# A change to a kernel

A Trainium2 kernel in Tile for eight cores. Each change is traced through the code before it is run; then its result is given, and at the end why.

## The inputs

From the reference program:

~~~python
kernel_name = 'mk_seq_postln_d1_jaxref_r8_65ff3b'
~~~

The reference program's inputs, by name, type and shape, before any split over the cores:

~~~text
L0_attn_hidden_states: bfloat16 [2, 1024, 128]
L0_attn_Wq: bfloat16 [128, 128]
L0_attn_bq: bfloat16 [128]
L0_attn_Wk: bfloat16 [128, 128]
L0_attn_bk: bfloat16 [128]
L0_attn_Wv: bfloat16 [128, 128]
L0_attn_bv: bfloat16 [128]
L0_ffn_ln1_g: bfloat16 [128]
L0_ffn_ln1_b: bfloat16 [128]
L0_ffn_ln2_g: bfloat16 [128]
L0_ffn_ln2_b: bfloat16 [128]
L0_ffn_wq: bfloat16 [128, 128]
L0_ffn_bq: bfloat16 [128]
L0_ffn_wk: bfloat16 [128, 128]
L0_ffn_bk: bfloat16 [128]
L0_ffn_wv: bfloat16 [128, 128]
L0_ffn_bv: bfloat16 [128]
L0_ffn_wo: bfloat16 [128, 128]
L0_ffn_bo: bfloat16 [128]
L0_ffn_gate_w: bfloat16 [128, 8]
L0_ffn_gate_b: bfloat16 [8]
L0_ffn_w1: bfloat16 [8, 128, 512]
L0_ffn_b1: bfloat16 [8, 512]
L0_ffn_w2: bfloat16 [8, 512, 128]
L0_ffn_b2: bfloat16 [8, 128]
~~~

## The kernel

This version passes the check below.

~~~python
import contextlib
import math
import concourse.bass as bass
from concourse import mybir
BF = mybir.dt.bfloat16
F16 = mybir.dt.float16
F32 = mybir.dt.float32
U32 = mybir.dt.uint32
ACT = mybir.ActivationFunctionType
OP = mybir.AluOpType
AX = mybir.AxisListType
ENG = mybir.EngineType
EPS = 1e-5
SCALE = 1.0 / math.sqrt(8.0)
SHIFT2 = 50.0
FW = 128
ACT_E = (1, 3, 5, 7)
def input_shard_spec():
    return {"L0_attn_hidden_states": ("core_a", None, None)}
def kernel(tc, ins, outs):
    nc = tc.nc
    A = lambda n: ins["L0_attn_" + n]
    Fn = lambda n: ins["L0_ffn_" + n]
    x2 = A("hidden_states")[0, :, :]
    out = outs[0]
    AD = F16
    with (
        tc.sbuf_pool(name="const", bufs=1) as cp,
        tc.sbuf_pool(name="work", bufs=2) as wp,
        tc.sbuf_pool(name="pbuf", bufs=4) as pp,
        tc.psum_pool(name="psO", bufs=2) as psO,
        tc.psum_pool(name="psM", bufs=2) as psM,
        tc.manual_schedule(engines={ENG.PE, ENG.Activation, ENG.SP, ENG.Pool, ENG.DVE}),
    ):
        spool = contextlib.ExitStack()
        psS = spool.enter_context(tc.psum_pool(name="psS", bufs=2))
        every = [cp.tile([128, 8, 128], AD, name=f"every{t}") for t in range(2)]
        fin_all = [cp.tile([128, 8, FW], BF, name=f"fin{t}") for t in range(2)]
        mine = [cp.tile([128, 128], AD, name=f"mine{t}") for t in range(2)]
        fin = [cp.tile([128, FW], BF, name=f"fmine{t}") for t in range(2)]
        xg = cp.tile([128, 8, 128], BF, name="xg")
        xsrc = x2.rearrange("(p c) f -> p c f", c=8)
        wqkv = cp.tile([128, 3, 128], BF, name="wqkv")
        colb = cp.tile([128, 9], BF, name="colb")
        col = lambda i, ap: nc.sync.dma_start(out=colb[:, i : i + 1], in_=ap[:].unsqueeze(1))
        nc.scalar.dma_start(out=wqkv[:, 1, :], in_=A("Wk")[:, :])
        nc.sync.dma_start(out=xg[:, 0:4, :], in_=xsrc[:, 0:4, :])
        nc.scalar.dma_start(out=wqkv[:, 0, :], in_=A("Wq")[:, :])
        nc.sync.dma_start(out=xg[:, 4:8, :], in_=xsrc[:, 4:8, :])
        nc.scalar.dma_start(out=wqkv[:, 2, :], in_=A("Wv")[:, :])
        nc.scalar.preload_act_table_set("natural_log_exp_and_others")
        col(0, A("bq"))
        col(1, A("bk"))
        pid = nc.partition_id()
        j4 = pid % 4
        b4 = (pid // 4) * 4
        xb = cp.tile([128, 2, 128], BF, name="xb")
        nc.sync.dma_start(out=xb[:, 0, :], in_=x2[bass.ds(j4 * 192 + 128, 128), :])
        bvb = cp.tile([128, 128], BF, name="bvb")
        nc.sync.dma_start(out=bvb[:], in_=A("bv")[:].unsqueeze(0).broadcast_to([128, 128]))
        nc.sync.dma_start(out=xb[0:64, 1, :], in_=x2[bass.ds(j4 * 192 + 256, 64), :])
        for g, base in enumerate((0, 960, 64, 896)):
            nc.sync.dma_start(
                out=xb[64 + 16 * g : 80 + 16 * g, 1, :],
                in_=x2[base : base + 64, :].rearrange("(p c) f -> p c f", c=4)[:, bass.ds(j4, 1), :],
            )
        col(2, Fn("ln1_g"))
        col(3, Fn("ln1_b"))
        w2x = cp.tile([128, 4, 128], BF, name="w2x")
        nc.sync.dma_start(out=w2x[:, 0, :], in_=Fn("wq")[:, :])
        col(4, Fn("bq"))
        nc.sync.dma_start(out=w2x[:, 1, :], in_=Fn("wk")[:, :])
        col(5, Fn("bk"))
        nc.sync.dma_start(out=w2x[:, 2, :], in_=Fn("wv")[:, :])
        nc.sync.dma_start(out=w2x[:, 3, :], in_=Fn("wo")[:, :])
        col(8, Fn("bv"))
        bob = cp.tile([128, 128], BF, name="bob")
        nc.sync.dma_start(out=bob[:], in_=Fn("bo")[:].unsqueeze(0).broadcast_to([128, 128]))
        col(6, Fn("ln2_g"))
        col(7, Fn("ln2_b"))
        gw = cp.tile([128, 8], BF, name="gw")
        nc.sync.dma_start(out=gw[:], in_=Fn("gate_w")[:, :])
        gb = cp.tile([128, 8], BF, name="gb")
        nc.sync.dma_start(out=gb[:], in_=Fn("gate_b")[:].unsqueeze(0).broadcast_to([128, 8]))
        b2s = cp.tile([8, 128], BF, name="b2s")
        nc.sync.dma_start(out=b2s[:], in_=Fn("b2")[:, :])
        vt = cp.tile([32, 128], BF, name="vt")
        nc.sync.dma_start(out=vt[:], in_=Fn("b1").rearrange("e (c f) -> (e c) f", f=128))
        w1s = cp.tile([128, 8, 512], BF, name="w1s")
        w2s = cp.tile([128, 32, 128], BF, name="w2s")
        def load_experts():
            nc.vector.tensor_copy(w1s[:, 0, 0:1], mine[1][:, 0:1])
            nc.sync.dma_start(out=w1s[:], in_=Fn("w1").rearrange("e h f -> h e f"))
            nc.vector.tensor_copy(w2s[:, 0, 0:1], mine[1][:, 0:1])
            nc.sync.dma_start(out=w2s[:], in_=Fn("w2").rearrange("e (c f) h -> f (e c) h", f=128))
        V1 = cp.tile([128, 11, 16, 9], BF, name="V1")
        V2 = cp.tile([128, 8, 16, 9], BF, name="V2")
        warm = cp.tile([128, 512], BF, name="warm")
        nc.vector.memset(warm[:], 0.0)
        nc.vector.memset(V1[:, :, :, 8:9], 1.0)
        nc.vector.memset(V1[0:64, 10, :, :], 0.0)
        nc.vector.memset(V2[:, :, :, 8:9], 1.0)
        ident = cp.tile([128, 128], BF, name="ident")
        nc.gpsimd.memset(ident[:], 1.0)
        nc.gpsimd.affine_select(
            out=ident[:], in_=ident[:], compare_op=OP.is_equal, fill=0.0, base=0,
            pattern=[[-1, 128]], channel_multiplier=1,
        )
        hm = cp.tile([128, 16], AD, name="hm")
        nc.gpsimd.memset(hm[:], 1.0)
        nc.gpsimd.affine_select(
            out=hm[:], in_=hm[:], compare_op=OP.is_ge, fill=0.0, base=0,
            pattern=[[-8, 16]], channel_multiplier=1,
        )
        nc.gpsimd.affine_select(
            out=hm[:], in_=hm[:], compare_op=OP.is_ge, fill=0.0, base=7,
            pattern=[[8, 16]], channel_multiplier=-1,
        )
        HM = cp.tile([128, 16, 128], AD, name="HM")
        for h in (0, 4, 8, 12):
            nc.vector.tensor_copy(HM[:, h : h + 4, :], hm[:, h : h + 4].unsqueeze(2).broadcast_to([128, 4, 128]))
        VEC = cp.tile([128, 9], F32, name="VEC")
        nc.gpsimd.tensor_copy(VEC[:, 0:2], colb[:, 0:2])
        bq1, bk1, g1, b1l, bq2, bk2, g2, b2l, _ = [VEC[:, i : i + 1] for i in range(9)]
        iota = cp.tile([128, 8], F32, name="iota")
        nc.gpsimd.iota(iota[:], pattern=[[1, 8]], base=0, channel_multiplier=0,
                       allow_small_or_imprecise_dtypes=True)
        ident16 = cp.tile([128, 128], AD, name="ident16")
        nc.gpsimd.tensor_copy(ident16[:], ident[:])
        mhalf = cp.tile([128, 1], F32, name="mhalf")
        nc.gpsimd.memset(mhalf[:], -0.5)
        WT = cp.tile([128, 3, 128], BF, name="WT")
        XT = cp.tile([128, 1088], BF, name="XT")
        KT = cp.tile([128, 1088], AD, name="KT")
        KC = cp.tile([128, 128], AD, name="KC")
        Qs = cp.tile([128, 256], AD, name="Qs")
        Qm = cp.tile([128, 2, 16, 128], AD, name="Qm")
        blk = lambda T: T[:, 64:1088].rearrange("p (b k) -> p b k", k=64)
        ptx = [psS.tile([128, 2048], BF, tag="S", name=f"ptx{i}") for i in range(2)]
        ptw = [psM.tile([128, 1024], BF, tag="m", name="ptwk"), psM.tile([128, 1024], BF, tag="m", name="ptwq")]
        pks = [psO.tile([128, 512], F32, tag="O", name=f"pk{i}") for i in range(2)]
        XTv = XT[:, 64:1088].rearrange("k (p c) -> k c p", c=8)
        pview = lambda i: ptx[i][:, 0:512].rearrange("k (c p) -> k c p", p=128)
        xtr = lambda c: nc.tensor.transpose(ptx[c // 4][:, c % 4 * 128 : (c % 4 + 1) * 128], xg[:, c, :], ident[:])
        pw = psO.tile([128, 512], F32, tag="O", name="pw")
        for _ in range(3):
            nc.tensor.matmul(pw[:], warm[:, 0:128], warm[:], start=True, stop=True)
        for c in range(4):
            xtr(c)
        nc.vector.tensor_copy(XTv[:, 0:4, :], pview(0))
        nc.tensor.transpose(ptw[0][:, 0:128], wqkv[:, 1, :], ident[:])
        nc.scalar.copy(WT[:, 1, :], ptw[0][:, 0:128])
        for c in range(4, 8):
            xtr(c)
        nc.scalar.copy(XTv[:, 4:8, :], pview(1))
        nc.tensor.transpose(ptw[1][:, 0:128], wqkv[:, 0, :], ident[:])
        nc.vector.tensor_copy(WT[:, 0, :], ptw[1][:, 0:128])
        for _ in range(2):
            nc.tensor.matmul(pw[:], warm[:, 0:128], warm[:], start=True, stop=True)
        def mask_heads(dst, q, h0, h1):
            nc.vector.tensor_tensor(
                out=dst[:, h0:h1, :], in0=q.unsqueeze(1).broadcast_to([128, h1 - h0, 128]), in1=HM[:, h0:h1, :],
                op=OP.mult,
            )
        pq = psM.tile([128, 512], F32, tag="m", name="pq")
        qwin = XT[:, bass.ds(j4 * 192 + 192, 192)]
        nc.tensor.matmul(pq[:, 0:192], WT[:, 0, :], qwin, start=True, stop=True)
        nc.vector.tensor_scalar(Qs[:, 0:192], pq[:, 0:192], bq1, None, op0=OP.add)
        pkc = psM.tile([128, 512], F32, tag="m", name="pkc")
        nc.tensor.matmul(pkc[:, 0:64], WT[:, 1, :], XT[:, 1024:1088], start=True, stop=True)
        nc.tensor.matmul(pkc[:, 64:128], WT[:, 1, :], XT[:, 64:128], start=True, stop=True)
        nc.scalar.activation(KC[:], pkc[:, 0:128], ACT.Identity, bias=bk1)
        for i in range(2):
            nc.tensor.matmul(pks[i][:], WT[:, 1, :], XT[:, 64 + i * 512 : i * 512 + 576], start=True, stop=True)
        nc.scalar.activation(KT[:, 64:576], pks[0][:], ACT.Identity, bias=bk1)
        for r in range(2):
            mask_heads(Qm[:, 0], Qs[:, 0:128], 4 * r, 4 * r + 4)
        nc.vector.tensor_scalar(KT[:, 576:1088], pks[1][:], bk1, None, op0=OP.add)
        mask_heads(Qm[:, 0], Qs[:, 0:128], 8, 16)
        nc.vector.tensor_copy(XT[:, 0:64], XT[:, 1024:1088])
        r4 = lambda ap: ap.rearrange("p (c h d) -> p c h d", h=16, d=8)
        win = lambda T, blk0: T[:, bass.ds(j4 * 192 + 128 + 64 * blk0, 128)]
        def key_cols(T, c):
            if c < 8:
                return T[:, c * 128 : c * 128 + 128]
            return win(T, {8: 0, 9: 2, 10: 3}[c])
        def vproj(chunks, s0, pool, tag):
            n = len(chunks)
            pv = pool.tile([128, 512], F32, tag=tag, name="pv")
            for i, c in enumerate(chunks):
                nc.tensor.matmul(pv[:, i * 128 : i * 128 + 128], key_cols(XT, c), WT[:, 2, :], start=True, stop=True)
            return pv
        def vA():
            ptv = psM.tile([128, 1024], BF, tag="m", name="ptwv")
            nc.tensor.transpose(ptv[:, 0:128], wqkv[:, 2, :], ident[:])
            nc.vector.tensor_copy(WT[:, 2, :], ptv[:, 0:128])
            pv = vproj([0, 8, 9], 0, psM, "m")
            nc.vector.tensor_copy(V1[:, 0, :, 0:8], pv[:, 0:128].rearrange("p (h d) -> p h d", d=8))
            nc.vector.tensor_copy(V1[:, 8:10, :, 0:8], r4(pv[:, 128:384]))
        def qB():
            pq = psM.tile([128, 512], F32, tag="m", name="pqg")
            for i, (lo, hi, st) in enumerate(((0, 16, 15), (1, 15, 13))):
                nc.tensor.matmul(
                    pq[:, i * 32 : i * 32 + 32], WT[:, 0, :],
                    blk(XT).rearrange("k b (p c) -> k b p c", c=4)[:, lo:hi:st, :, bass.ds(j4, 1)], start=True, stop=True,
                )
            nc.vector.tensor_scalar(Qs[:, 192:256], pq[:, 0:64], bq1, None, op0=OP.add)
            mask_heads(Qm[:, 1], Qs[:, 128:256], 0, 8)
            mask_heads(Qm[:, 1], Qs[:, 128:256], 8, 16)
        def vB(chunks):
            pv = vproj(chunks, 0, psM, "m")
            if chunks[-1] == 10:
                nc.vector.tensor_copy(V1[64:128, 10, :, 0:8], pv[64:128, 384:512].rearrange("p (h d) -> p h d", d=8))
                chunks = chunks[:-1]
            n = len(chunks)
            nc.vector.tensor_copy(V1[:, chunks[0] : chunks[0] + n, :, 0:8], r4(pv[:, 0 : n * 128]))
        xbv = cp.tile([128, 2, 128], F32, name="xbv")
        def resid():
            nc.gpsimd.tensor_tensor(
                out=xbv[:], in0=xb[:], in1=bvb[:].unsqueeze(1).broadcast_to([128, 2, 128]), op=OP.add
            )
        def vecs():
            nc.gpsimd.tensor_copy(VEC[:, 2:9], colb[:, 2:9])
        chk = cp.tile([128, 4, 16], F32, name="chk")
        okt = cp.tile([128, 4], F32, name="okt")
        with tc.collective(
            replica_groups=[list(range(8))],
            shared_outs=[every[0][:], every[1][:], fin_all[0][:], fin_all[1][:]],
            sems=4,
        ) as cc:
            class Job:
                def __init__(self, pair, Q, K, O, V, shift, fix, tot, sset):
                    self.pair, self.Q, self.K, self.O, self.V = pair, Q, K, O, V
                    self.shift, self.fix, self.tot, self.sset = shift, fix, tot, sset
                def S(self):
                    self.s = psS.tile([128, 1024], F32, tag="S", name="S")
                    self.pieces = []
                    for k, unit in enumerate(self.pair):
                        off = 512 * k
                        for (vc, q0, nq, hs) in unit:
                            n = len(hs) * nq
                            nc.tensor.matmul(
                                self.s[:, off : off + n], self.K(vc), self.Q(hs[0], len(hs), q0, nq),
                                start=True, stop=True,
                            )
                            self.pieces.append((off, nq, vc, q0, hs))
                            off += n
                        self.width = off
                def E(self):
                    self.p = pp.tile([128, 1024], BF, tag="P", name="P")
                    w = self.width
                    nc.scalar.activation(self.p[:, 0:w], self.s[:, 0:w], ACT.Exp, bias=self.shift, scale=SCALE)
                def F(self):
                    return any([self.fix(self.p, off, nq, vc, hs) for (off, nq, vc, q0, hs) in self.pieces])
                def PV(self):
                    O, sset = self.O(), self.sset
                    for (off, nq, vc, q0, hs) in self.pieces:
                        for a, h in enumerate(hs):
                            n = sset.get(h, 0) + nq
                            first = not sset
                            sset[h] = n
                            nc.tensor.matmul(
                                O[q0 : q0 + nq, h, :], self.p[:, off + a * nq : off + (a + 1) * nq], self.V(vc, h),
                                start=first, stop=(n == self.tot), skip_group_check=True,
                            )
            def s1_jobs(t):
                u = []
                hsr = [list(range(4 * r, 4 * r + 4)) for r in range(4)]
                if t == 0:
                    for c in (0, 8, 9):
                        u += [[(c, 0, 128, hs)] for hs in hsr]
                    u = u[0:2] + u[4:12] + u[2:4]
                else:
                    u += [[(0, 0, 128, hs)] for hs in hsr]
                    u += [[(9, 0, 64, hs), (10, 0, 64, hs)] for hs in hsr]
                    u += [[(c, 64, 32, hs) for c in (2, 3, 4, 5)] for hs in hsr]
                    u.append([(6, 64, 32, hs) for hs in hsr])
                    u += [[(1, 64, 48, hs), (7, 64, 64, hs)] for hs in hsr]
                    u = u[:8] + [x for r in range(4) for x in (u[8 + r], u[13 + r])] + [u[12]]
                return [u[i : i + 2] for i in range(0, len(u), 2)]
            def fixA(P, off, nq, vc, hs):
                v = P[:, off : off + 512].rearrange("p (h q) -> p h q", h=4)
                if vc == 8:
                    nc.gpsimd.memset(v[0:64, :, 64:128], 0.0)
                elif vc == 9:
                    nc.gpsimd.memset(v[64:128, :, 0:64], 0.0)
                return vc >= 8
            def fixB(P, off, nq, vc, hs):
                if vc == 7:
                    v = P[:, off : off + 256].rearrange("p (h q) -> p h q", h=4)
                    nc.gpsimd.memset(v[:, :, 32:48], 0.0)
                return vc == 7
            nofix = lambda *a: False
            def rstd(var, name, scale=None, act=False):
                rs = wp.tile([128, 1], F32, tag="rs" + name, name="rs")
                ve = wp.tile([128, 1], F32, tag="ve" + name, name="ve")
                if scale is None:
                    nc.vector.tensor_scalar(ve[:], var, EPS, None, op0=OP.add)
                else:
                    nc.vector.tensor_scalar(ve[:], var, scale, EPS * EPS, op0=OP.mult, op1=OP.add)
                if act:
                    nc.scalar.activation(rs[:], ve[:], ACT.Ln)
                    nc.scalar.activation(rs[:], rs[:], ACT.Exp, scale=-0.5)
                else:
                    nc.gpsimd.tensor_tensor(out=rs[:], in0=ve[:], in1=mhalf[:], op=OP.pow)
                return rs
            def stats(y):
                st = wp.tile([128, 6], F32, tag="st", name="st")
                nc.vector.bn_stats(st[:], y)
                mv = wp.tile([128, 2], F32, tag="mv", name="mv")
                nc.vector.bn_aggr(mv[:], st[:])
                return mv[:, 0:1], mv[:, 1:2]
            def normed(O, k, dst):
                rec = wp.tile([128, 16], F32, tag="rec", name="rec")
                nc.vector.reciprocal(rec[:], O[:, :, 8])
                nc.vector.tensor_tensor(
                    out=dst.rearrange("p (h d) -> p h d", d=8), in0=O[:, :, 0:8],
                    in1=rec[:].unsqueeze(2).broadcast_to([128, 16, 8]), op=OP.mult,
                )
                nc.vector.tensor_copy(chk[:, k, :], O[:, :, 8])
            x1 = cp.tile([128, 2, 128], F32, name="x1")
            Q2m = cp.tile([128, 2, 16, 128], AD, name="Q2m")
            K2T = cp.tile([128, 2, 512], AD, name="K2T")
            class Fin1:
                def __init__(self, t):
                    self.t = t
                def a(self, O):
                    t = self.t
                    self.y = y = wp.tile([128, 128], F32, tag="y", name="y")
                    normed(O, t, y[:])
                    nc.vector.tensor_tensor(out=y[:], in0=y[:], in1=xbv[:, t, :], op=OP.add)
                    self.m, self.v = stats(y[:])
                    rs = rstd(self.v, "a", 1.0 + EPS)
                    self.z = wp.tile([128, 128], AD, tag="z", name="z")
                    nc.vector.tensor_scalar(self.z[:], y[:], self.m, rs[:], op0=OP.subtract, op1=OP.mult)
                def b(self):
                    t = self.t
                    pz = psM.tile([128, 1024], AD, tag="m", name="pz")
                    nc.tensor.transpose(pz[:, 0:128], self.z[:], ident16[:])
                    nc.vector.tensor_scalar(mine[t][:], pz[:, 0:128], g1, b1l, op0=OP.mult, op1=OP.add)
                    inc = cc.remote_dma_broadcast_einops(
                        every[t][:], mine[t][:], remote_sem=cc.sems[t], repeat="R p f -> S p R f"
                    )
                    cc.wait_inc(cc.sems[t], inc, acquire=[every[t][:]])
                def c(self):
                    t = self.t
                    pq = psM.tile([128, 512], F32, tag="m", name="pq2")
                    nc.tensor.matmul(pq[:, 0:128], w2x[:, 0, :], mine[t][:], start=True, stop=True)
                    q2 = wp.tile([128, 128], AD, tag="q2", name="q2")
                    nc.vector.tensor_scalar(q2[:], pq[:, 0:128], bq2, None, op0=OP.add)
                    mask_heads(Q2m[:, t], q2[:], 0, 8)
                    mask_heads(Q2m[:, t], q2[:], 8, 16)
                def x1(self):
                    rs1 = rstd(self.v, "b")
                    nc.vector.tensor_scalar(
                        x1[:, self.t, :], self.y[:], self.m, rs1[:], op0=OP.subtract, op1=OP.mult
                    )
                def d(self):
                    t = self.t
                    pk = psM.tile([128, 512], F32, tag="m", name="pk3")
                    nc.tensor.matmul(pk[:], w2x[:, 1, :], every[t][:, bass.ds(b4, 4), :], start=True, stop=True)
                    nc.vector.tensor_scalar(K2T[:, t, :], pk[:], bk2, None, op0=OP.add)
                def e(self):
                    t = self.t
                    pv = psM.tile([128, 512], F32, tag="m", name="pv3")
                    for s in range(4):
                        nc.tensor.matmul(
                            pv[:, s * 128 : s * 128 + 128], every[t][:, bass.ds(b4 + s, 1), :], w2x[:, 2, :],
                            start=True, stop=True,
                        )
                    nc.vector.tensor_copy(V2[:, 4 * t : 4 * t + 4, :, 0:8], r4(pv[:]))
            bo2 = cp.tile([128, 128], F32, name="bo2")
            bvc = cp.tile([128, 128], BF, name="bvc")
            B1C = cp.tile([128, 32], F32, name="B1C")
            NB1 = cp.tile([128, 32], F32, name="NB1")
            B1b = cp.tile([128, 32], BF, name="B1b")
            bw = cp.tile([128, 8], AD, name="bw")
            b2f = [cp.tile([128, 128], AD, name=f"b2f{t}") for t in range(2)]
            for t in range(2):
                nc.vector.memset(b2f[t][:], 0.0)
            esel = cp.tile([128, 8, 128], AD, name="esel")
            nc.vector.tensor_copy(esel[:], ident16[:, 0:8].unsqueeze(2).broadcast_to([128, 8, 128]))
            dvsel = cp.tile([8, 1], F32, name="dvsel")
            nc.gpsimd.memset(dvsel[:], 1.0)
            for e in ACT_E:
                nc.gpsimd.affine_select(
                    out=dvsel[:], in_=dvsel[:], compare_op=OP.not_equal, fill=0.0, base=-e,
                    pattern=[[0, 1]], channel_multiplier=1,
                )
            def biases():
                pb = psM.tile([128, 512], F32, tag="m", name="pb")
                nc.gpsimd.tensor_copy(bvc[:], VEC[:, 8:9].broadcast_to([128, 128]))
                nc.tensor.matmul(pb[:, 0:128], bvc[:], w2x[:, 3, :], start=True, stop=True)
                nc.vector.tensor_tensor(out=bo2[:], in0=pb[:, 0:128], in1=bob[:], op=OP.add)
                pt = psM.tile([128, 1024], BF, tag="m", name="ptv")
                nc.tensor.transpose(pt[:, 0:32], vt[:], ident[0:32, 0:32])
                nc.vector.tensor_copy(B1C[:], pt[:, 0:32])
                nc.vector.tensor_scalar(NB1[:], B1C[:], -1.0, None, op0=OP.mult)
                nc.vector.tensor_copy(B1b[:], pt[:, 0:32])
            def fold1():
                pf = psM.tile([128, 512], F32, tag="m", name="pf")
                for e in range(8):
                    for c in range(4):
                        i = e * 4 + c
                        nc.tensor.matmul(
                            pf[:, e : e + 1], w2s[:, i, :], B1b[:, i : i + 1], start=(c == 0), stop=(c == 3),
                        )
                nc.vector.tensor_copy(bw[:], pf[:, 0:8])
            def fold2():
                pt = psM.tile([128, 1024], AD, tag="m", name="ptf")
                nc.tensor.transpose(pt[0:8, 0:128], bw[:], ident16[:])
                nc.vector.tensor_tensor(out=b2f[0][0:8, :], in0=pt[0:8, 0:128], in1=b2s[:], op=OP.add)
                nc.vector.scalar_tensor_tensor(
                    out=b2f[1][0:8, :], in0=pt[0:8, 0:128], scalar=dvsel[:], in1=b2s[:], op0=OP.mult, op1=OP.add
                )
            class Tail:
                def __init__(self, t, exposed):
                    self.t, self.exposed = t, exposed
                    self.mids, self.pms = {}, {}
                def a(self, O):
                    t = self.t
                    self.on = wp.tile([128, 128], AD, tag="on", name="on")
                    normed(O, 2 + t, self.on[:])
                def pre(self):
                    self.x1b = wp.tile([128, 128], F32, tag="x1b", name="x1b")
                    nc.gpsimd.tensor_tensor(out=self.x1b[:], in0=x1[:, self.t, :], in1=bo2[:], op=OP.add)
                def b(self):
                    pz = psM.tile([128, 1024], AD, tag="m", name="pzo")
                    nc.tensor.transpose(pz[:, 0:128], self.on[:], ident16[:])
                    self.onT = wp.tile([128, 128], AD, tag="onT", name="onT")
                    nc.vector.tensor_copy(self.onT[:], pz[:, 0:128])
                def c(self):
                    po = psM.tile([128, 512], F32, tag="m", name="po")
                    nc.tensor.matmul(po[:, 0:128], self.onT[:], w2x[:, 3, :], start=True, stop=True)
                    self.x2t = wp.tile([128, 128], F32, tag="x2t", name="x2t")
                    nc.vector.tensor_tensor(out=self.x2t[:], in0=po[:, 0:128], in1=self.x1b[:], op=OP.add)
                    m, v = stats(self.x2t[:])
                    rs = rstd(v, "c", act=self.exposed)
                    self.z = wp.tile([128, 128], AD, tag="z2", name="z2")
                    nc.vector.tensor_scalar(self.z[:], self.x2t[:], m, rs[:], op0=OP.subtract, op1=OP.mult)
                    self.acc0 = wp.tile([128, 128], F32, tag="acc0", name="acc0")
                    nc.gpsimd.tensor_tensor(out=self.acc0[:], in0=self.x2t[:], in1=x1[:, self.t, :], op=OP.add)
                def d(self):
                    pz = psM.tile([128, 1024], AD, tag="m", name="pz2")
                    nc.tensor.transpose(pz[:, 0:128], self.z[:], ident16[:])
                    self.h2 = wp.tile([128, 128], AD, tag="h2", name="h2")
                    nc.vector.tensor_scalar(self.h2[:], pz[:, 0:128], g2, b2l, op0=OP.mult, op1=OP.add)
                def gate(self):
                    pg = psM.tile([128, 512], F32, tag="m", name="pg")
                    nc.tensor.matmul(pg[:, 0:8], self.h2[:], gw[:], start=True, stop=True)
                    lgt = wp.tile([128, 8], F32, tag="lgt", name="lgt")
                    nc.vector.tensor_tensor(out=lgt[:], in0=pg[:, 0:8], in1=gb[:], op=OP.add)
                    mx = wp.tile([128, 8], F32, tag="mx", name="mx")
                    nc.vector.max(mx[:], lgt[:])
                    ix = wp.tile([128, 8], U32, tag="ix", name="ix")
                    nc.vector.max_index(ix[:], mx[:], lgt[:])
                    ixf = wp.tile([128, 1], F32, tag="ixf", name="ixf")
                    nc.vector.tensor_copy(ixf[:], ix[:, 0:1])
                    self.oh = wp.tile([128, 8], F32, tag="oh", name="oh")
                    nc.vector.tensor_scalar(self.oh[:], iota[:], ixf[:], None, op0=OP.is_equal)
                def w1(self, e):
                    if self.exposed:
                        pm = psT.tile([128, 512], F32, tag="t", name="pmt")
                    else:
                        pm = psM.tile([128, 512], F32, tag="m", name="pm")
                    for f in range(4):
                        nc.tensor.matmul(
                            pm[:, f * 128 : f * 128 + 128], w1s[:, e, f * 128 : f * 128 + 128], self.h2[:],
                            start=True, stop=True,
                        )
                    mid = wp.tile([128, 512], AD, tag="mid", name="mid", bufs=4)
                    if self.exposed and e in ACT_E:
                        for f in range(4):
                            sl = slice(f * 128, f * 128 + 128)
                            nc.scalar.activation(mid[:, sl], pm[:, sl], ACT.Relu, bias=B1C[:, e * 4 + f : e * 4 + f + 1])
                    else:
                        nc.vector.tensor_tensor(
                            out=mid[:].rearrange("p (c q) -> p c q", c=4),
                            in0=pm[:].rearrange("p (c q) -> p c q", c=4),
                            in1=NB1[:, e * 4 : e * 4 + 4].unsqueeze(2).broadcast_to([128, 4, 128]), op=OP.max,
                        )
                    self.mids[e] = mid
                def w2(self, e):
                    mid = self.mids[e]
                    if self.exposed:
                        py = psM.tile([128, 512], F32, tag="m", name="py")
                    else:
                        py = psO.tile([128, 512], F32, tag="O", name="py")
                    nc.tensor.matmul(py[:, 0:128], esel[:, e, :], b2f[self.t][:], start=True, stop=False)
                    for f in range(4):
                        nc.tensor.matmul(
                            py[:, 0:128], mid[:, f * 128 : f * 128 + 128], w2s[:, e * 4 + f, :],
                            start=False, stop=(f == 3),
                        )
                    nc.vector.scalar_tensor_tensor(
                        out=self.acc0[:], in0=py[:, 0:128], scalar=self.oh[:, e : e + 1], in1=self.acc0[:],
                        op0=OP.mult, op1=OP.add,
                    )
                def fin(self):
                    t = self.t
                    m, v = stats(self.acc0[:])
                    rs = rstd(v, "f", act=self.exposed)
                    nc.vector.tensor_scalar(fin[t][:, 0:128], self.acc0[:], m, rs[:], op0=OP.subtract, op1=OP.mult)
                    inc = cc.remote_dma_broadcast_einops(
                        fin_all[t][:], fin[t][:], remote_sem=cc.sems[2 + t], repeat="R p f -> S p R f"
                    )
                    cc.wait_inc(cc.sems[2 + t], inc, acquire=[fin_all[t][:]])
            OT = {}
            def O1(t):
                def get():
                    if ("1", t) not in OT:
                        OT["1", t] = psO.tile([128, 16, 9], F32, tag="O", name=f"O1{t}")
                    return OT["1", t]
                return get
            def O2(t):
                def get():
                    if ("2", t) not in OT:
                        OT["2", t] = psO.tile([128, 16, 9], F32, tag="O", name=f"O2{t}")
                    return OT["2", t]
                return get
            K1f = lambda vc: key_cols(KT, vc) if vc else KC[:]
            V1f = lambda vc, h: V1[:, vc, h, :]
            K2f = lambda vc: K2T[:, vc // 4, (vc % 4) * 128 : (vc % 4) * 128 + 128]
            V2f = lambda vc, h: V2[:, vc, h, :]
            jobs = []
            for t in range(2):
                ss = {}
                Q = lambda h, n, q0, nq, t=t: Qm[:, t, h : h + n, q0 : q0 + nq]
                tot = 384 if t == 0 else 128 + 128 + 112 + 160
                jobs += [Job(p, Q, K1f, O1(t), V1f, 0.0, fixA if t == 0 else fixB, tot, ss) for p in s1_jobs(t)]
            nA1 = 6
            n1 = len(jobs)
            for t in range(2):
                ss = {}
                Q = lambda h, n, q0, nq, t=t: Q2m[:, t, h : h + n, q0 : q0 + nq]
                us = [[(vc, 0, 128, list(range(4 * r, 4 * r + 4)))] for vc in range(8) for r in range(4)]
                jobs += [
                    Job(us[i : i + 2], Q, K2f, O2(t), V2f, -SHIFT2, nofix, 1024, ss) for i in range(0, 32, 2)
                ]
            n = len(jobs)
            nA2 = n1 + 16
            f1 = [Fin1(t) for t in range(2)]
            tl = [Tail(0, False), Tail(1, True)]
            fill = {}
            at = lambda i, f: fill.setdefault(i, []).append(f)
            at(0, qB)
            at(1, lambda: vB([1, 2, 3, 4]))
            at(2, lambda: vB([5, 6, 7, 10]))
            at(2, resid)
            at(nA1, vecs)
            s = nA1 - 1
            at(s, lambda: f1[0].a(OT["1", 0]))
            at(s + 3, f1[0].b)
            at(s + 4, f1[0].c)
            at(s + 5, f1[0].x1)
            at(s + 6, f1[0].d)
            at(s + 6, f1[0].e)
            s = n1 - 1
            at(s, lambda: f1[1].a(OT["1", 1]))
            at(s + 3, f1[1].b)
            at(s + 4, f1[1].c)
            at(s + 6, f1[1].d)
            at(s + 7, f1[1].e)
            at(s + 3, load_experts)
            at(s + 8, f1[1].x1)
            at(s + 9, biases)
            at(s + 10, tl[0].pre)
            at(s + 10, tl[1].pre)
            at(nA2 + 1, fold1)
            at(nA2 + 4, fold2)
            s = nA2 - 1
            t0 = tl[0]
            at(s, lambda: t0.a(OT["2", 0]))
            at(s + 2, t0.b)
            at(s + 3, t0.c)
            at(s + 6, t0.d)
            at(s + 7, t0.gate)
            for e in range(8):
                at(min(s + 8 + e, n - 1), lambda e=e: t0.w1(e))
                if e:
                    at(min(s + 8 + e, n - 1), lambda e=e: t0.w2(e - 1))
            at(n - 1, lambda: t0.w2(7))
            at(n - 1, t0.fin)
            jobs[0].S()
            jobs[0].E()
            jobs[1].S()
            jobs[1].E()
            vA()
            pend = []
            for i in range(n):
                if i + 2 < n:
                    jobs[i + 2].S()
                    jobs[i + 2].E()
                for j in pend:
                    j.PV()
                pend = []
                if jobs[i].F():
                    pend.append(jobs[i])
                else:
                    jobs[i].PV()
                for f in fill.get(i, []):
                    f()
            spool.close()
            mids = lambda b: out[b, 128:896, :].rearrange("(j p) f -> p j f", p=192)
            for b in range(2):
                nc.sync.dma_start(out=mids(b)[0:128], in_=fin_all[0][:, 4 * b : 4 * b + 4, 0:128])
            with tc.psum_pool(name="psT", bufs=4) as psT:
                t1 = tl[1]
                t1.a(OT["2", 1])
                t1.b()
                t1.c()
                t1.d()
                t1.gate()
                for e in range(4):
                    t1.w1(e)
                for e in range(8):
                    t1.w2(e)
                    if e + 4 < 8:
                        t1.w1(e + 4)
                t1.fin()
            for b in range(2):
                eng = (nc.sync, nc.scalar)[b]
                eng.dma_start(out=mids(b)[128:192], in_=fin_all[1][0:64, 4 * b : 4 * b + 4, :])
            for g, base in enumerate((0, 960, 64, 896)):
                eng = (nc.sync, nc.gpsimd, nc.scalar, nc.gpsimd)[g]
                eng.dma_start(
                    out=out[:, base : base + 64, :].rearrange("b (p j) f -> p b (j f)", j=4),
                    in_=fin_all[1][64 + 16 * g : 80 + 16 * g, :, :].rearrange("p (b j) f -> p b (j f)", b=2),
                )
~~~

## The check

Each version is built for the chip and then run in the instruction-level simulator with its race detector on. The run must end, and the outputs must be finite and agree with the reference within bounds. A version can fail by a data race, a semaphore race, a deadlock, NaN or inf, wrong values, a read of memory that it has not written, or a refusal by the build. The simulator fills memory that was never written with NaN and refuses most reads of bytes that still belong to an earlier tile. Tile gives a tile its slot at its first write; tiles of one tag take their slots in the order in which the code first writes them, while other ready work may be reordered; a deadlock over slots is found when the kernel is built.

## Change 1, to the kernel above

~~~diff
--- before.py
+++ after.py
@@ -14,7 +14,7 @@
 SCALE = 1.0 / math.sqrt(8.0)
 SHIFT2 = 50.0
 FW = 128
-ACT_E = (1, 3, 5, 7)
+ACT_E = (0, 2, 4, 6)
 def input_shard_spec():
     return {"L0_attn_hidden_states": ("core_a", None, None)}
 def kernel(tc, ins, outs):
@@ -122,13 +122,14 @@
         VEC = cp.tile([128, 9], F32, name="VEC")
         nc.gpsimd.tensor_copy(VEC[:, 0:2], colb[:, 0:2])
         bq1, bk1, g1, b1l, bq2, bk2, g2, b2l, _ = [VEC[:, i : i + 1] for i in range(9)]
-        iota = cp.tile([128, 8], F32, name="iota")
-        nc.gpsimd.iota(iota[:], pattern=[[1, 8]], base=0, channel_multiplier=0,
-                       allow_small_or_imprecise_dtypes=True)
+        iota = cp.tile([128, 8], U32, name="iota")
+        nc.gpsimd.iota(iota[:], pattern=[[1, 8]], base=0, channel_multiplier=0)
         ident16 = cp.tile([128, 128], AD, name="ident16")
         nc.gpsimd.tensor_copy(ident16[:], ident[:])
         mhalf = cp.tile([128, 1], F32, name="mhalf")
         nc.gpsimd.memset(mhalf[:], -0.5)
+        epst = cp.tile([128, 1], F32, name="epst")
+        nc.gpsimd.memset(epst[:], EPS)
         WT = cp.tile([128, 3, 128], BF, name="WT")
         XT = cp.tile([128, 1088], BF, name="XT")
         KT = cp.tile([128, 1088], AD, name="KT")
@@ -293,16 +294,16 @@
             nofix = lambda *a: False
             def rstd(var, name, scale=None, act=False):
                 rs = wp.tile([128, 1], F32, tag="rs" + name, name="rs")
+                if act:
+                    nc.scalar.activation(rs[:], var, ACT.Ln, bias=epst[:])
+                    nc.scalar.activation(rs[:], rs[:], ACT.Exp, scale=-0.5)
+                    return rs
                 ve = wp.tile([128, 1], F32, tag="ve" + name, name="ve")
                 if scale is None:
                     nc.vector.tensor_scalar(ve[:], var, EPS, None, op0=OP.add)
                 else:
                     nc.vector.tensor_scalar(ve[:], var, scale, EPS * EPS, op0=OP.mult, op1=OP.add)
-                if act:
-                    nc.scalar.activation(rs[:], ve[:], ACT.Ln)
-                    nc.scalar.activation(rs[:], rs[:], ACT.Exp, scale=-0.5)
-                else:
-                    nc.gpsimd.tensor_tensor(out=rs[:], in0=ve[:], in1=mhalf[:], op=OP.pow)
+                nc.gpsimd.tensor_tensor(out=rs[:], in0=ve[:], in1=mhalf[:], op=OP.pow)
                 return rs
             def stats(y):
                 st = wp.tile([128, 6], F32, tag="st", name="st")
@@ -317,6 +318,7 @@
                     out=dst.rearrange("p (h d) -> p h d", d=8), in0=O[:, :, 0:8],
                     in1=rec[:].unsqueeze(2).broadcast_to([128, 16, 8]), op=OP.mult,
                 )
+            def sums(O, k):
                 nc.vector.tensor_copy(chk[:, k, :], O[:, :, 8])
             x1 = cp.tile([128, 2, 128], F32, name="x1")
             Q2m = cp.tile([128, 2, 16, 128], AD, name="Q2m")
@@ -329,6 +331,7 @@
                     self.y = y = wp.tile([128, 128], F32, tag="y", name="y")
                     normed(O, t, y[:])
                     nc.vector.tensor_tensor(out=y[:], in0=y[:], in1=xbv[:, t, :], op=OP.add)
+                    sums(O, t)
                     self.m, self.v = stats(y[:])
                     rs = rstd(self.v, "a", 1.0 + EPS)
                     self.z = wp.tile([128, 128], AD, tag="z", name="z")
@@ -421,6 +424,7 @@
                     t = self.t
                     self.on = wp.tile([128, 128], AD, tag="on", name="on")
                     normed(O, 2 + t, self.on[:])
+                    sums(O, 2 + t)
                 def pre(self):
                     self.x1b = wp.tile([128, 128], F32, tag="x1b", name="x1b")
                     nc.gpsimd.tensor_tensor(out=self.x1b[:], in0=x1[:, self.t, :], in1=bo2[:], op=OP.add)
@@ -454,10 +458,10 @@
                     nc.vector.max(mx[:], lgt[:])
                     ix = wp.tile([128, 8], U32, tag="ix", name="ix")
                     nc.vector.max_index(ix[:], mx[:], lgt[:])
-                    ixf = wp.tile([128, 1], F32, tag="ixf", name="ixf")
-                    nc.vector.tensor_copy(ixf[:], ix[:, 0:1])
                     self.oh = wp.tile([128, 8], F32, tag="oh", name="oh")
-                    nc.vector.tensor_scalar(self.oh[:], iota[:], ixf[:], None, op0=OP.is_equal)
+                    nc.vector.tensor_tensor(
+                        out=self.oh[:], in0=iota[:], in1=ix[:, 0:1].broadcast_to([128, 8]), op=OP.is_equal
+                    )
                 def w1(self, e):
                     if self.exposed:
                         pm = psT.tile([128, 512], F32, tag="t", name="pmt")
@@ -480,19 +484,31 @@
                             in1=NB1[:, e * 4 : e * 4 + 4].unsqueeze(2).broadcast_to([128, 4, 128]), op=OP.max,
                         )
                     self.mids[e] = mid
+                def gate2(self):
+                    self.ohb = wp.tile([128, 8], AD, tag="ohb", name="ohb")
+                    nc.vector.tensor_copy(self.ohb[:], self.oh[:])
+                    pz = psM.tile([128, 1024], AD, tag="m", name="pz3")
+                    nc.tensor.transpose(pz[0:8, 0:128], self.ohb[:], ident16[:])
+                    self.ohT = wp.tile([8, 128], AD, tag="ohT", name="ohT")
+                    nc.vector.tensor_copy(self.ohT[:], pz[0:8, 0:128])
+                def gate3(self):
+                    pbb = psO.tile([128, 512], F32, tag="O", name="pbb")
+                    nc.tensor.matmul(pbb[:, 0:128], self.ohT[:], b2f[self.t][0:8, :], start=True, stop=True)
+                    nc.vector.tensor_tensor(out=self.acc0[:], in0=pbb[:, 0:128], in1=self.acc0[:], op=OP.add)
                 def w2(self, e):
                     mid = self.mids[e]
                     if self.exposed:
                         py = psM.tile([128, 512], F32, tag="m", name="py")
+                        nc.tensor.matmul(py[:, 0:128], esel[:, e, :], b2f[self.t][:], start=True, stop=False)
                     else:
                         py = psO.tile([128, 512], F32, tag="O", name="py")
-                    nc.tensor.matmul(py[:, 0:128], esel[:, e, :], b2f[self.t][:], start=True, stop=False)
                     for f in range(4):
                         nc.tensor.matmul(
                             py[:, 0:128], mid[:, f * 128 : f * 128 + 128], w2s[:, e * 4 + f, :],
-                            start=False, stop=(f == 3),
+                            start=(not self.exposed and f == 0), stop=(f == 3),
                         )
-                    nc.vector.scalar_tensor_tensor(
+                    eng = nc.gpsimd if self.exposed else nc.vector
+                    eng.scalar_tensor_tensor(
                         out=self.acc0[:], in0=py[:, 0:128], scalar=self.oh[:, e : e + 1], in1=self.acc0[:],
                         op0=OP.mult, op1=OP.add,
                     )
@@ -571,16 +587,18 @@
             s = nA2 - 1
             t0 = tl[0]
             at(s, lambda: t0.a(OT["2", 0]))
-            at(s + 2, t0.b)
-            at(s + 3, t0.c)
-            at(s + 6, t0.d)
-            at(s + 7, t0.gate)
+            at(s + 1, t0.b)
+            at(s + 2, t0.c)
+            at(s + 5, t0.d)
+            at(s + 6, t0.gate)
             for e in range(8):
-                at(min(s + 8 + e, n - 1), lambda e=e: t0.w1(e))
+                at(s + 6 + e, lambda e=e: t0.w1(e))
                 if e:
-                    at(min(s + 8 + e, n - 1), lambda e=e: t0.w2(e - 1))
-            at(n - 1, lambda: t0.w2(7))
-            at(n - 1, t0.fin)
+                    at(s + 6 + e, lambda e=e: t0.w2(e - 1))
+            at(s + 10, t0.gate2)
+            at(s + 11, t0.gate3)
+            at(s + 14, lambda: t0.w2(7))
+            at(s + 14, t0.fin)
             jobs[0].S()
             jobs[0].E()
             jobs[1].S()
~~~

### Trace

1. Hunks in order.
 - `ACT_E` becomes (0, 2, 4, 6).
 - `iota` becomes a U32 tile [128, 8]. `epst` [128, 1] F32 is new and memset to EPS on Pool.
 - `rstd` with `act` runs Ln directly on `var` with `bias=epst[:]`.
 - The `chk` copy leaves `normed` for a new `sums`, called in `Fin1.a` and `Tail.a`.
 - `gate` drops `ixf` and compares `iota` with `ix[:, 0:1]` by `tensor_tensor`.
 - `gate2` and `gate3` are new: tags "ohb" and "ohT" in `wp`, "m" in `psM`, "O" in `psO`.
 - `w2` keeps the `esel` matmul only when exposed, changes `start`, and picks `eng`.
 - The fill indices of `t0` move earlier.

2. `ACT_E`. A VectorE expert computes max(pm, -b1), which is relu(pm + b1) - b1, so b1·w2 has to be added back. A ScalarE expert computes relu(pm + b1) and must not get it. Could the fold still use the odd experts? `for e in ACT_E:` zeroes `dvsel` by the same name, and `b2f[1]` uses `dvsel`. `w1` tests `e in ACT_E` too. All three uses follow the constant. For t = 0 no expert runs on ScalarE, and `b2f[0]` has the full fold.

3. `iota` and `oh`. The Pool iota writes 0..7 as U32, exact integers. `ix` is U32, written by `max_index` just before. `is_equal` on values below 8 is exact in the fp32 datapath, and the output `oh` is F32. `in0` and `in1` both lie in SBUF at partition 0, so their start quadrants agree. `ix[:, 0:1].broadcast_to([128, 8])` is a step-0 read within the partition. Nothing wrong is found there.

4. `rstd` with `act`. Only `Tail(1, True)` passes `act=True`, in `c` (name "c") and `fin` (name "f"). Both have `scale=None`, so the old value var + EPS equals the new Ln argument var + bias. `epst` is written whole by `nc.gpsimd.memset(epst[:], EPS)` before that read, and it is a [128, 1] per-partition bias. `var` is `mv[:, 1:2]` in SBUF. The non-act branch still writes `ve` before the pow. Same values.

5. `sums`. `chk[:, k, :]` receives `O[:, :, 8]` after the y add in `Fin1.a`, and directly after `normed` in `Tail.a`. Each `O` is still live: for `O2` of t = 0 the slot's next user is a later first write of tag "O", which has to follow this read. `chk` has no printed reader. k takes 0 and 1 from `Fin1`, 2 and 3 from `Tail`, within [128, 4, 16].

6. Fill indices with numbers. `s1_jobs(0)` gives 12 units, 6 jobs. `s1_jobs(1)` gives 4 + 4 + 4 + 1 + 4 = 17 units, 9 jobs. So n1 = 15, nA2 = 31, n = 47, and s = 30 for t0.
 - a at 30, b at 31, c at 32, d at 35, gate at 36.
 - w1(0) at 36, after gate; w1(1) and w2(0) at 37; w1(7) and w2(6) at 43; w2(7) and fin at 44.
 - gate2 at 40, gate3 at 41; the largest index 44 is below 47, so every entry is reached.
 Is `b2f[0]` ready for gate3? fold2 sits at nA2 + 4 = 35, before 41. `tl[0].pre` sits at 14 + 10 = 24, before c at 32. `self.acc0` is created in c at 32, before w2(0) at 37. fin at 44 follows gate3 and w2(7).

7. Slots of tag "O" (2 bufs). From job 31 on, `O2(1)` holds one slot to the end. The other, freed when `O2(0)` is read at 30, serves the `py` tiles from 37, and `pbb` at 41 among them. At 41 the list order is w1(5), w2(4), gate3, so `pbb` takes the slot after py(4) is read by VectorE, and py(5) after `pbb` is read. Each tile is read out before the next is written, so no cycle forms. `pz3` in tag "m" is likewise consumed inside gate2.

8. gate2 and gate3 shapes. `ohb` [128, 8] F16 is transposed with `ident16` into `pz[0:8, 0:128]` F16, a transpose that keeps the input dtype. `ohT` [8, 128] as stationary and `b2f[t][0:8, :]` [8, 128] as moving contract over 8 partitions into [128, 128]. That adds the chosen expert's folded bias once, which equals the former per-expert `esel` row times `oh`. Values agree for t = 0.

9. `w2` accumulation flags. Not exposed: f = 0 has `start=True`, the group opens properly. Exposed: `esel` opens with `start=True`, and the four matmuls have `start=False`. Both groups are sound.

10. `eng = nc.gpsimd if self.exposed else nc.vector`. For t = 1, `exposed` is True, so `eng` is Pool. The instruction is `eng.scalar_tensor_tensor(out=self.acc0[:], in0=py[:, 0:128], ...)`. Where does `py` live in this branch? `py = psM.tile([128, 512], F32, tag="m", name="py")`, and `psM` is `tc.psum_pool(name="psM", bufs=2)`. Is there a copy to SBUF between? None stands between the last matmul and this instruction. So Pool reads PSUM directly. The Trainium skill's page "PSUM — Partial Sum Buffer" says GpSimd has no path to PSUM at all, and that an op there with a PSUM operand is refused by the compiler back end's verifier. Other Pool operations of the kernel, such as `acc0` in c, `x1b` and the pow in `rstd`, use SBUF operands only.

11. Is the branch reached? `t1.w2(e)` is called for e = 0..7 in the `psT` block, unconditionally, with `tl[1] = Tail(1, True)`. Eight such instructions are built on every core. The engine is named explicitly and is not chosen by the scheduler.

12. Weighing. The schedule, slots, values and new SBUF reads hold in steps 2 to 9. The Pool read of the PSUM tile `py` in the exposed `w2` is certain and independent of timing, and it is met before any simulation. The forecast is that the build refuses the kernel over an operand that GpSimd may not access.

Verdict before the run: the build refuses it (chance of passing: 3 in 100).

### Result

The version was refused by the build.

~~~text
ValueError: I-1427: Engine Pool is invalid for TensorScalarPtr instruction. Must be DVE. A scalar_tensor_tensor runs only on the Vector engine (DVE), and the compiler refuses the program. Use nc.vector.scalar_tensor_tensor
~~~

## Trying a fix

The message rejects the instruction that step 10 singled out, but gives another ground than its PSUM operand: a TensorScalarPtr, which scalar_tensor_tensor builds, is invalid on engine Pool and must be on DVE. The change added `eng = nc.gpsimd if self.exposed else nc.vector`. `tl[1] = Tail(1, True)` makes `eng` Pool in `t1.w2(e)` for e = 0 to 7, so eight such instructions are asked for. Moving `py` to SBUF would cure only step 10's ground and leave the opcode on Pool. A repair that keeps scalar_tensor_tensor has to give the operation to VectorE in both branches, where it may also read `py` from PSUM. The other printed scalar_tensor_tensor, in `fold2`, is already on nc.vector, and the remaining Pool arithmetic is tensor_tensor and tensor_copy on SBUF tiles.

~~~diff
--- before.py
+++ after.py
@@ -508,6 +508,5 @@
                             start=(not self.exposed and f == 0), stop=(f == 3),
                         )
-                    eng = nc.gpsimd if self.exposed else nc.vector
-                    eng.scalar_tensor_tensor(
+                    nc.vector.scalar_tensor_tensor(
                         out=self.acc0[:], in0=py[:, 0:128], scalar=self.oh[:, e : e + 1], in1=self.acc0[:],
                         op0=OP.mult, op1=OP.add,
~~~

Both branches of w2 return to the engine the message demands, and one PSUM input beside SBUF operands is legal there. The patch adds no tile, count or space. What the refusal may have hidden is the U32 iota, the U32 comparison with its F32 output, and the gate2 and gate3 path. Steps 3, 6, 7 and 8 hold for these on recount, so a pass is expected, with a small doubt over the integer operands. Chance of passing: 90 in 100.

The patched version passed the check.

The pass confirms that the engine choice alone stood in the way; the patched version was not run on a chip. The patch cures the fault for the check and adds no order of its own. It gives up only the move of the exposed accumulation to Pool. "Both branches of w2 return" is false: the branch for t = 0 was on VectorE already. The new gate path passed only with the rest.

## Why change 1 failed

The deciding rule, that scalar_tensor_tensor runs only on VectorE, comes from the message. It concerns the instruction and its engine, not where the operands lie. Before the change, `w2` called `nc.vector.scalar_tensor_tensor(` for both values of t, which protected it.

The PSUM operand `py` on Pool is a separate breach, which the message does not report. Putting the operation back on VectorE removes both.

On a chip. The build refuses this version, so no program exists and nothing reaches a chip.

The trace in hindsight. The forecast of a refusal was right, but on a ground that the message does not give: step 10 found the right instruction and refused it for its PSUM operand.

Step 12 is false in "the build refuses the kernel over an operand that GpSimd may not access": the refusal is over the engine of scalar_tensor_tensor, whatever its operands. The PSUM breach of step 10 is real in the code but unreported.

The recount in step 6 holds: 12 and 17 units give 6 and 9 jobs, so n1 = 15, nA2 = 31, n = 47, and the last fill index of t0 is 44. Step 11's eight calls also hold. The refusal exercised none of steps 2 to 9; the patched version ran the code that they judge, and passed.

To carry over. When a change moves an instruction to another engine, check first that this engine has the instruction at all, as with scalar_tensor_tensor on Pool here, and then separately that the engine can reach each operand's memory.
